# A change to a kernel

A Trainium2 kernel in raw Bass for eight cores. Each change is traced through the code before it is run; then its result is given, and at the end why.

## The inputs

From the reference program:

~~~python
kernel_name = 'mk_flamingo_gated_d1_seqx_r4_6cda47'
~~~

The reference program's inputs, by name, type and shape, before any split over the cores:

~~~text
x: float32 [16, 256, 512]
ctx_2048: float32 [16, 256, 512]
g_xattn: float32 [1]
g_ffn: float32 [1]
L0_xattn_time_decay: float32 [512]
L0_xattn_time_first: float32 [512]
L0_ffn_gate_w: float32 [8, 512]
L0_ffn_wd: float32 [8, 128, 512]
L0_ffn_bd: float32 [8, 128]
L0_ffn_wu: float32 [8, 512, 128]
L0_ffn_bu: float32 [8, 512]
L0_ffn_ws_d: float32 [128, 512]
L0_ffn_bs_d: float32 [128]
L0_ffn_ws_u: float32 [512, 128]
L0_ffn_bs_u: float32 [512]
~~~

## The kernel

This version passes the check below. Parts that the changes do not touch are left out, as marked.

~~~python
import numpy as np
import concourse.bass as bass
from concourse import mybir
from contextlib import ExitStack
B, T, C = 16, 256, 512
NE, BOT = 8, 128
P = 128
CORES = 8
ROWS = B * T // CORES
NT = ROWS // P
TILES_PER_SEQ = T // P
NC = C // P
NH = NE + 1
NG, PER_G = 3, 3
GROUP_H = PER_G * BOT
GROUP = [NE + GROUP_H, GROUP_H, GROUP_H]
GROUP_AT = [0, NC * GROUP[0], NC * (GROUP[0] + GROUP[1])]
WD_COLS = NC * sum(GROUP)
SLOT = P + 1
KB = 64
SPLIT_UP = 2
PLAIN = NG - 1
EPS = 1e-5
O_ID = 0
O_TD = O_ID + P
O_TF = O_TD + NC
O_GX = O_TF + NC
O_IOTA = O_GX + 2
N_SMALL = O_IOTA + NE
def build(nc, x, ctx, smalls, bias_up, bias_down, w_down, w_up, out):
    F32, F32R, U32 = mybir.dt.float32, mybir.dt.float32r, mybir.dt.uint32
    ACT = mybir.ActivationFunctionType
    ALU = mybir.AluOpType
    EXP_TANH, LN_EXP, GELU_TANH = "exp_and_others", "natural_log_exp_and_others", "gelu_and_others"
# ... lines 35 to 38 left out
    with stack:
        def sb(name, shape, dt=F32):
            return stack.enter_context(nc.sbuf_tensor(name, shape, dt))
        def ps(name, shape):
            return stack.enter_context(nc.psum_tensor(name, shape, F32))
        def sem(name):
            return stack.enter_context(nc.semaphore(name))
        wd_raw = sb("wd_raw", [P, WD_COLS])
        wu_raw = sb("wu_raw", [P, NH, C])
        wd_hi = sb("wd_hi", [P, WD_COLS], F32R)
        wd_lo = sb("wd_lo", [P, WD_COLS], F32R)
        wu_hi = sb("wu_hi", [P, NH, C], F32R)
        wu_lo = sb("wu_lo", [P, NH, C], F32R)
        bu_raw = sb("bu_raw", [KB, C])
        bu = sb("bu", [P, C], F32R)
# ... lines 54 to 59 left out
        pk = sb("pk", [P, NT, C])
        cv = sb("cv", [P, NT, C])
        nd = sb("nd", [P, 2, NC, 2, SLOT])
        decay_row = sb("decay_row", [P, NC, 2, SLOT])
        recip = sb("recip", [P, 2, NC, P])
        normed = sb("normed", [P, C])
        n_all = sb("n_all", [P, NC, P])
        n_hi = sb("n_hi", [P, NC, P], F32R)
        n_lo = sb("n_lo", [P, NC, P], F32R)
        act_h = sb("act_h", [P, NG, PER_G, BOT])
        h_all = sb("h_all", [P, NH, P])
        h_hi = sb("h_hi", [P, NH, P], F32R)
        h_lo = sb("h_lo", [P, NH, P], F32R)
# ... lines 73 to 84 left out
        first, both = sb("first", [P, NT, NE]), sb("both", [P, NT, 2, NE])
# ... lines 86 to 88 left out
        down_ps = ps("down_ps", [P, NG, C])
# ... lines 90 to 92 left out
        iota = sm[:, O_IOTA:O_IOTA + NE]
        def wd_at(w, g, c):
            at = GROUP_AT[g] + c * GROUP[g]
            return w[:, at:at + GROUP[g]]
        def wd_pair(w, g, half):
            at, n = GROUP_AT[g] + 2 * half * GROUP[g], 2 * GROUP[g]
            return w[:, at:at + n]
        def group_bias(g):
            at = sum(GROUP[:g])
            return bd[:, at:at + GROUP[g]]
        HALVES, WHOLE = [(0, 2), (2, NC)], [(0, NC)]
        PARTS = [HALVES] + [WHOLE] * (NT - 1)
        CUTS = [HALVES] * (NT - 1) + [WHOLE]
        def count_to(of, t, part=-1):
            before = sum(len(q) for q in of[:t])
            return before + (len(of[t]) if part < 0 else part + 1)
        def parts_to(t, part=-1):
            return count_to(PARTS, t, part)
        def cuts_to(t, part=-1):
            return count_to(CUTS, t, part)
        def low_to(t, g):
            return NG * (t - SPLIT_UP) + g + 1
        small_in, bu_in, bd_in = sem("small_in"), sem("bu_in"), sem("bd_in")
        x_in = [sem(f"x_in{t}") for t in range(NT)]
        ctx_in = [sem(f"ctx_in{t}") for t in range(NT)]
        wd_in = [sem(f"wd_in{g}") for g in range(NG)]
        wu_in = [sem(f"wu_in{g}") for g in range(NG)]
        out_done = [sem(f"out_done{t}") for t in range(NT)]
        wd_hi_done, wd_lo_done = sem("wd_hi_done"), sem("wd_lo_done")
        wu_hi_done, wu_neg_done = sem("wu_hi_done"), sem("wu_neg_done")
        wu_lo_done = [sem(f"wu_lo_done{g}") for g in range(NG)]
        bu_zero, bu_hi_done, bu_done = sem("bu_zero"), sem("bu_hi_done"), sem("bu_done")
        bd_zero, bd_hi_done, bd_lo_done, bd_done = sem("bd_zero"), sem("bd_hi_done"), sem("bd_lo_done"), sem("bd_done")
        pm_done, comb_zero, parts_zero = sem("pm_done"), sem("comb_zero"), sem("parts_zero")
        u_split, tanh_done, tg_done = sem("u_split"), sem("tanh_done"), sem("tg_done")
# ... lines 128 to 134 left out
        sc_done, carry_done, scan_done, nd_done = sem("sc_done"), sem("carry_done"), sem("scan_done"), sem("nd_done")
        ln_done, r0_done, dr_done, r1_done = sem("ln_done"), sem("r0_done"), sem("dr_done"), sem("r1_done")
        y_done, yT_done, x1_done = sem("y_done"), sem("yT_done"), sem("x1_done")
        bn2_done, mv2_done, ve2_done = sem("bn2_done"), sem("mv2_done"), sem("ve2_done")
        rs2_done = sem("rs2_done")
        norm_done, normT_done = sem("norm_done"), sem("normT_done")
        n_all_done, n_hi_done, n_lo_done = sem("n_all_done"), sem("n_hi_done"), sem("n_lo_done")
        down_done, gate_step, th_done = sem("down_done"), sem("gate_step"), sem("th_done")
        parts_step, combT_sb = sem("parts_step"), sem("combT_sb")
        gelu_done, scale_done, hT_done = sem("gelu_done"), sem("scale_done"), sem("hT_done")
        h_out_done, h_lo_done = sem("h_out_done"), sem("h_lo_done")
        up_done, fin_done = sem("up_done"), sem("fin_done")
        GS = 8
        block = stack.enter_context(nc.Block())
        @block.sync
        def _(sp):
            def load_x(t):
                sp.dma_start(xs[:, t, :], x_d[t]).then_inc(x_in[t], 16)
            def load_ctx(t):
                sp.dma_start(cv[:, t, :], ctx_d[t]).then_inc(ctx_in[t], 16)
            def load_down(g):
                at = slice(GROUP_AT[g], GROUP_AT[g] + NC * GROUP[g])
                sp.dma_start(wd_raw[:, at], w_down[:, at]).then_inc(wd_in[g], 16)
            def load_up(g):
                at = slice(PER_G * g, PER_G * (g + 1))
                sp.dma_start(wu_raw[:, at, :].rearrange("p n c -> p (n c)"),
                             w_up[:, PER_G * g * C:PER_G * (g + 1) * C]).then_inc(wu_in[g], 16)
            load_x(0)
            sp.dma_start(sm[:, :], smalls).then_inc(small_in, 16)
            load_ctx(0)
            load_x(1)
            load_ctx(1)
            sp.dma_start(bd_raw[:, :], bias_down).then_inc(bd_in, 16)
            load_down(0)
            load_x(2)
            load_down(1)
            load_down(2)
            load_ctx(2)
            for g in range(NG):
                load_up(g)
            sp.dma_start(bu_raw[:, :], bias_up).then_inc(bu_in, 16)
            load_x(3)
            load_ctx(3)
            for t in range(NT):
                sp.wait_ge(fin_done, t + 1)
                sp.dma_start(out_d[t], xs[:, t, :]).then_inc(out_done[t], 16)
            for t in range(NT):
                sp.wait_ge(out_done[t], 16)
        @block.tensor
        def _(pe):
            def keep_warm(n):
                for _ in range(n):
                    nc.tensor.matmul(up_ps[:, 0:P], ident, ident, start=True, stop=True)
            def front_part(t, half, k):
                src = (cv, pk)[k]
                for c in (2 * half, 2 * half + 1):
                    last = nc.tensor.transpose(front_ps[:, c, k, :], src[:, t, c * P:(c + 1) * P], ident)
                return last
            def transpose_first():
                for half in range(2):
                    pe.wait_ge(p_done, half + 1)
                    front_part(0, half, 1)
                for half in range(2):
                    pe.wait_ge(pv_done, half + 1)
                    front_part(0, half, 0).then_inc(pT_done, 1)
            def transpose_front(t, half):
                pe.wait_ge(nd_done, NC * (t - 1) + 2 * half + 2)
                pe.wait_ge(pv_done, parts_to(t))
                front_part(t, half, 1)
                front_part(t, half, 0).then_inc(pT_done, 1)
            def transpose_y(t):
                if t >= 1:
                    pe.wait_ge(gelu_done, NG * (t - 1) + 2)
                for part, (a, b) in enumerate(CUTS[t]):
                    pe.wait_ge(y_done, cuts_to(t, part))
                    for c in range(a, b):
                        last = nc.tensor.transpose(down_ps[:, 1, c * P:(c + 1) * P], nd[:, t % 2, c, 0, 0:P], ident)
                last.then_inc(yT_done, 1)
            def transpose_normed(t):
                pe.wait_ge(norm_done, t + 1)
                if t >= 1:
                    pe.wait_ge(gelu_done, NG * (t - 1) + 3)
                for c in range(NC):
                    last = nc.tensor.transpose(down_ps[:, 2, c * P:(c + 1) * P], normed[:, c * P:(c + 1) * P], ident)
                last.then_inc(normT_done, 1)
            def add_bias(g):
                nc.tensor.matmul(down_ps[:, g, 0:GROUP[g]], pm[:, :], group_bias(g), start=False, stop=True) \
                    .then_inc(down_done, 1)
            def down_plain(t, g):
                acc = down_ps[:, g, 0:GROUP[g]]
                pe.wait_ge(wd_in[g], 16)
                pe.wait_ge(n_all_done, 1)
                for c in range(NC):
                    if c == NC // 2:
                        transpose_h(t, 0)
                    nc.tensor.matmul(acc, n_all[:, c, :], wd_at(wd_raw, g, c), start=(c == 0), stop=False)
                add_bias(g)
            def down_high(t, g):
                acc = down_ps[:, g, 0:GROUP[g]]
                if t >= 1:
                    pe.wait_ge(gelu_done, NG * (t - 1) + g + 1)
                if g == 0 and t >= 1:
                    pe.wait_ge(gate_step, GS * (t - 1) + 1)
                if g == 1:
                    pe.wait_ge(x1_done, t + 1)
                if g == 2:
                    pe.wait_ge(n_lo_done, t + 1)
                if t < 2:
                    pe.wait_ge(wd_hi_done, 2 * g + 2)
                for c in range(NC):
                    pe.wait_ge(n_hi_done, parts_to(t, c // 2 if len(PARTS[t]) > 1 else 0))
                    nc.tensor.matmul(acc, n_hi[:, c, :], wd_at(wd_hi, g, c), start=(c == 0), stop=False)
            def down_low(t, g):
                acc = down_ps[:, g, 0:GROUP[g]]
                pe.wait_ge(n_lo_done, t + 1)
                for c in range(NC):
                    nc.tensor.matmul(acc, n_lo[:, c, :], wd_at(wd_hi, g, c), start=False, stop=False)
                for c in range(NC):
                    if t >= 1 and g == NG - 1 and c == NC // 2:
                        transpose_h(t, 0)
                    if t < 2:
                        pe.wait_ge(wd_lo_done, NC * g + c + 1)
                    nc.tensor.matmul(acc, n_hi[:, c, :], wd_at(wd_lo, g, c), start=False, stop=False)
                if t == 0 and g == 0:
                    pe.wait_ge(bd_done, 32)
                    pe.wait_ge(pm_done, 2)
                add_bias(g)
            def transpose_h(t, g):
                j = NG * t + g
                pe.wait_ge(scale_done, j + 1)
                if j >= 2:
                    pe.wait_ge(h_out_done, j - 1)
                    if (j - 2) // NG >= SPLIT_UP:
                        pe.wait_ge(h_lo_done, low_to((j - 2) // NG, (j - 2) % NG))
                for i in range(PER_G):
                    last = nc.tensor.transpose(hT_ps[:, j % 2, i * P:(i + 1) * P], act_h[:, g, i, :], ident)
                last.then_inc(hT_done, 1)
            def transpose_shares(t):
                pe.wait_ge(parts_step, 2 * t + 2)
                pe.wait_ge(h_out_done, NG * t + 1)
                if t >= SPLIT_UP:
                    pe.wait_ge(h_lo_done, low_to(t, 0))
                nc.tensor.transpose(hT_ps[0:KB, t % 2, GROUP_H:GROUP_H + P],
                                    parts[:, t, :, :].rearrange("p k e -> p (k e)").bitcast(F32),
                                    ident)
            def add_shares(t):
                pe.wait_ge(combT_sb, t + 1)
                if t == 0:
                    pe.wait_ge(bu_done, 1)
                nc.tensor.matmul(up_ps[:, :], combT[:, :], bu[:, :], start=False, stop=False)
            def up_plain(t, i):
                g = i // PER_G
                pe.wait_ge(h_out_done, NG * t + g + 1)
                if i == 0 and t >= 1:
                    pe.wait_ge(fin_done, t)
                if t == 0:
                    pe.wait_ge(wu_in[g], 16)
                if i == NH - 1:
                    add_shares(t)
                mm = nc.tensor.matmul(up_ps[:, :], h_all[:, i, :], wu_raw[:, i, :], start=(i == 0), stop=(i == NH - 1))
                if i % PER_G == PER_G - 1:
                    mm.then_inc(up_done, 1)
# ... lines 297 to 316 left out
                last.then_inc(up_done, 1)
            pe.wait_ge(small_in, 16)
            keep_warm(4)
            transpose_first()
            keep_warm(26)
            transpose_y(0)
            keep_warm(9)
            transpose_normed(0)
            down_high(0, 0)
            down_high(0, 1)
            down_low(0, 0)
            transpose_front(1, 0)
            transpose_front(1, 1)
            down_low(0, 1)
            down_plain(0, 2)
            transpose_h(0, 1)
            for i in range(PER_G):
                up_plain(0, i)
            transpose_shares(0)
            transpose_h(0, 2)
            up_plain(0, 3)
# ... lines 338 to 374 left out
        def _(act):
            def exp_k(t):
                act.wait_ge(nm1_done, t + 1)
                for a, b in PARTS[t]:
                    nc.scalar.activation(pk[:, t, a * P:b * P], xs[:, t, a * P:b * P], ACT.Exp,
                                         bias=nm1[:, t:t + 1], scale=rs1[:, t:t + 1]).then_inc(p_done, 1)
            def decay_rows(half):
                at = slice(2 * half, 2 * half + 2)
                nc.scalar.activation(decay_row[:, at, :, 1:SLOT],
                                     decay[:, at].unsqueeze(2).unsqueeze(3).to_broadcast([P, 2, 2, P]),
                                     ACT.Copy).then_inc(decay_row_done, 1)
            def scan_copy(t, half):
                if t >= 2:
                    act.wait_ge(y_done, cuts_to(t - 2))
                    act.wait_ge(carry_done, t)
                act.wait_ge(pT_done, 2 * t + half + 1)
                for c in (2 * half, 2 * half + 1):
                    nc.scalar.activation(nd[:, t % 2, c, :, 1:SLOT], front_ps[:, c, :, :],
                                         ACT.Copy, scale=s_old[:, c:c + 1]).then_inc(sc_done, 1)
            def reciprocals(t, part):
                a, b = CUTS[t][part]
                act.wait_ge(nd_done, NC * t + b)
                if t >= 2:
                    act.wait_ge(y_done, cuts_to(t - 2))
                nc.scalar.activation(recip[:, t % 2, a:b, :], nd[:, t % 2, a:b, 1, 0:P], ACT.Ln).then_inc(ln_done, 1)
                act.wait_ge(ln_done, cuts_to(t, part))
                nc.scalar.activation(recip[:, t % 2, a:b, :], recip[:, t % 2, a:b, :], ACT.Exp,
                                     scale=-1.0).then_inc(r0_done, 1)
            def norm_hi(t):
                act.wait_ge(normT_done, t + 1)
                if t >= 1:
                    act.wait_ge(down_done, NG * t)
                for a, b in PARTS[t]:
                    nc.scalar.activation(n_hi[:, a:b, :].rearrange("p c n -> p (c n)"),
                                         down_ps[:, 2, a * P:b * P], ACT.Copy).then_inc(n_hi_done, 1)
            def norm_whole():
                act.wait_ge(n_lo_done, 1)
                nc.scalar.activation(n_all[:, :, :].rearrange("p c n -> p (c n)"), down_ps[:, 2, :],
                                     ACT.Copy).then_inc(n_all_done, 1)
            def gelu(t, g):
                j = NG * t + g
                act.wait_ge(down_done, j + 1)
                if t >= 1:
                    act.wait_ge(hT_done, j - NG + 1)
                if g == 0:
                    act.wait_ge(gate_step, GS * t + 1)
                at = GROUP[g] - GROUP_H
                nc.scalar.activation(act_h[:, g, :, :].rearrange("p i b -> p (i b)"), down_ps[:, g, at:at + GROUP_H],
                                     ACT.Gelu).then_inc(gelu_done, 1)
            def gate_tanh(t):
                act.wait_ge(gate_step, GS * t + 3)
                nc.scalar.activation(th[:, t:t + 1], gap[:, t:t + 1], ACT.Tanh, scale=-0.5).then_inc(th_done, 1)
            def h_out(t, g):
                j = NG * t + g
                act.wait_ge(hT_done, j + 1)
                to = h_all if t < SPLIT_UP else h_hi
                if t not in (0, SPLIT_UP):
                    act.wait_ge(up_done, j - NG + 1)
                nc.scalar.activation(to[:, PER_G * g:PER_G * (g + 1), :].rearrange("p i n -> p (i n)"),
                                     hT_ps[:, j % 2, 0:GROUP_H], ACT.Copy).then_inc(h_out_done, 1)
            def shares_copy(t):
                act.wait_ge(hT_done, NG * t + NG)
                if t >= 1:
                    act.wait_ge(up_done, NG * t)
                else:
                    act.wait_ge(comb_zero, 1)
                nc.scalar.activation(combT[0:KB, :], hT_ps[0:KB, t % 2, GROUP_H:GROUP_H + P],
                                     ACT.Copy).then_inc(combT_sb, 1)
            def down_high(g, half):
                act.wait_ge(wd_in[g], 16)
                nc.scalar.activation(wd_pair(wd_hi, g, half), wd_pair(wd_raw, g, half),
                                     ACT.Copy).then_inc(wd_hi_done, 1)
            def place_bias(k, half, ready):
                act.wait_ge(ready, 1)
                nc.scalar.dma_start(bd[k:k + 1, NE:].rearrange("o (n b) -> o n b", b=BOT).bitcast(F32),
                                    half[:, :].bitcast(F32)).then_inc(bd_done, 16)
            def up_high(i):
                act.wait_ge(wu_in[i // PER_G], 16)
                nc.scalar.activation(wu_hi[:, i, :], wu_raw[:, i, :], ACT.Copy).then_inc(wu_hi_done, 1)
            def up_negate(i):
                act.wait_ge(wu_in[i // PER_G], 16)
                nc.scalar.activation(wu_lo[:, i, :], wu_raw[:, i, :], ACT.Copy, scale=-1.0).then_inc(wu_neg_done, 1)
            nc.scalar.preload_act_table_set(EXP_TANH)
            act.wait_ge(small_in, 16)
# ... lines 459 to 462 left out
            act.wait_ge(u_split, 2)
            nc.scalar.activation(s_old[:, :], s_old[:, :], ACT.Exp, scale=-1.0).then_inc(scales_done, 1)
            act.wait_ge(decay_step, 1)
            nc.scalar.activation(decay[:, :], rate[:, :], ACT.Exp, scale=-1.0).then_inc(decay_step, 1)
            nc.scalar.activation(s_new[:, :], s_new[:, :], ACT.Exp).then_inc(scales_done, 1)
            act.wait_ge(decay_step, 2)
# ... lines 469 to 473 left out
            act.wait_ge(bd_in, 16)
            nc.scalar.activation(bd_hi[:, :], bd_raw[:, :], ACT.Copy).then_inc(bd_hi_done, 1)
            reciprocals(0, 0)
            down_high(0, 0)
            reciprocals(0, 1)
            down_high(0, 1)
            act.wait_ge(bd_zero, 1)
            place_bias(0, bd_hi, bd_hi_done)
            place_bias(1, bd_lo, bd_lo_done)
            down_high(1, 0)
            down_high(1, 1)
            norm_hi(0)
            exp_k(1)
            nc.scalar.preload_act_table_set(GELU_TANH)
            norm_whole()
            scan_copy(1, 0)
            scan_copy(1, 1)
            up_high(0)
            up_high(1)
            gelu(0, 0)
            gate_tanh(0)
            gelu(0, 1)
            up_high(2)
            h_out(0, 0)
            up_negate(0)
            gelu(0, 2)
            nc.scalar.preload_act_table_set(LN_EXP)
            h_out(0, 1)
            reciprocals(1, 0)
            reciprocals(1, 1)
            act.wait_ge(bu_in, 16)
            act.wait_ge(bu_zero, 1)
            nc.scalar.activation(bu[0:KB, :], bu_raw[:, :], ACT.Copy).then_inc(bu_hi_done, 1)
            shares_copy(0)
            h_out(0, 2)
            down_high(2, 0)
            down_high(2, 1)
            exp_k(2)
            nc.scalar.preload_act_table_set(GELU_TANH)
            norm_hi(1)
            up_high(3)
            up_negate(1)
            up_negate(2)
            gelu(1, 0)
            gate_tanh(1)
            scan_copy(2, 0)
            scan_copy(2, 1)
            gelu(1, 1)
            up_high(4)
            h_out(1, 0)
            up_high(5)
            gelu(1, 2)
            nc.scalar.preload_act_table_set(LN_EXP)
            h_out(1, 1)
            reciprocals(2, 0)
            reciprocals(2, 1)
            up_negate(3)
            shares_copy(1)
            h_out(1, 2)
            exp_k(3)
            nc.scalar.preload_act_table_set(GELU_TANH)
            up_negate(4)
            up_negate(5)
            norm_hi(2)
            up_high(6)
            up_high(7)
            gelu(2, 0)
            gate_tanh(2)
            scan_copy(3, 0)
            scan_copy(3, 1)
            up_high(8)
            gelu(2, 1)
            h_out(2, 0)
            for i in range(6, NH):
                up_negate(i)
            gelu(2, 2)
            nc.scalar.preload_act_table_set(LN_EXP)
            h_out(2, 1)
            reciprocals(3, 0)
            shares_copy(2)
            h_out(2, 2)
            nc.scalar.preload_act_table_set(GELU_TANH)
            norm_hi(3)
            gelu(3, 0)
            gate_tanh(3)
            gelu(3, 1)
            h_out(3, 0)
            gelu(3, 2)
            h_out(3, 1)
            shares_copy(3)
            h_out(3, 2)
        @block.vector
        def _(dve):
            V = nc.vector
            def measure1(t):
                dve.wait_ge(x_in[t], 16)
                V.bn_stats(bn1[:, t, :], xs[:, t, :]).then_inc(bn1_done, 1)
            def merge1(t):
                dve.wait_ge(bn1_done, t + 1)
                V.bn_aggr(mv1[:, t, :], bn1[:, t, :]).then_inc(mv1_done, 1)
                dve.wait_ge(mv1_done, t + 1)
                V.tensor_scalar(ve1[:, t:t + 1], mv1[:, t, 1:2], EPS, None, ALU.add).then_inc(ve1_done, 1)
            def shift1(t):
                dve.wait_ge(rs1_done, t + 1)
                V.scalar_tensor_tensor(nm1[:, t:t + 1], mv1[:, t, 0:1], -1.0, rs1[:, t:t + 1], ALU.mult,
                                       ALU.mult).then_inc(nm1_done, 1)
            def weigh_ctx(t):
                dve.wait_ge(ctx_in[t], 16)
                for part, (a, b) in enumerate(PARTS[t]):
                    at = slice(a * P, b * P)
                    dve.wait_ge(p_done, parts_to(t, part))
                    V.tensor_tensor(cv[:, t, at], cv[:, t, at], pk[:, t, at], ALU.mult).then_inc(pv_done, 1)
            def carry(t):
                before = nd[:, t % 2, :, :, 0:1]
                if t >= 2:
                    dve.wait_ge(y_done, cuts_to(t - 2))
                if t % TILES_PER_SEQ == 0:
                    V.memset(before, 0.0).then_inc(carry_done, 1)
                else:
                    dve.wait_ge(scan_done, 2 * t)
                    V.tensor_copy(before, nd[:, (t - 1) % 2, :, :, P:SLOT]).then_inc(carry_done, 1)
            def scan(t, half):
                at = slice(2 * half, 2 * half + 2)
                dve.wait_ge(sc_done, NC * t + 2 * half + 2)
                dve.wait_ge(carry_done, t + 1)
                if t == 0:
                    dve.wait_ge(row_zero, 1)
                    dve.wait_ge(decay_row_done, half + 1)
                row = nd[:, t % 2, at, :, :].rearrange("p c k s -> p (c k s)")
                V.tensor_tensor_scan(row, decay_row[:, at, :, :].rearrange("p c k s -> p (c k s)"), row, 0.0,
                                     ALU.mult, ALU.add).then_inc(scan_done, 1)
            def present(t, half):
                dve.wait_ge(scan_done, 2 * t + half + 1)
                if t == 0:
                    dve.wait_ge(scales_done, 2)
                for c in (2 * half, 2 * half + 1):
                    V.scalar_tensor_tensor(nd[:, t % 2, c, :, 0:P], front_ps[:, c, :, :],
                                           s_new[:, c:c + 1], nd[:, t % 2, c, :, 0:P], ALU.mult,
                                           ALU.add).then_inc(nd_done, 1)
            def quotient(t, part):
                a, b = CUTS[t][part]
                r = recip[:, t % 2, a:b, :]
                num, den = nd[:, t % 2, a:b, 0, 0:P], nd[:, t % 2, a:b, 1, 0:P]
                dve.wait_ge(r0_done, cuts_to(t, part))
                V.tensor_tensor(den, den, r, ALU.mult).then_inc(dr_done, 1)
                dve.wait_ge(dr_done, cuts_to(t, part))
                V.scalar_tensor_tensor(r, den, 2.0, r, ALU.subtract, ALU.mult).then_inc(r1_done, 1)
                dve.wait_ge(r1_done, cuts_to(t, part))
                V.tensor_tensor(num, num, r, ALU.mult).then_inc(y_done, 1)
            def residual(t):
                dve.wait_ge(yT_done, t + 1)
                if t == 0:
                    dve.wait_ge(tg_done, 2)
                V.scalar_tensor_tensor(xs[:, t, :], down_ps[:, 1, :], tg[:, 0:1], xs[:, t, :], ALU.mult,
                                       ALU.add).then_inc(x1_done, 1)
            def stats2(t):
                dve.wait_ge(x1_done, t + 1)
                V.bn_stats(bn2[:, t, :], xs[:, t, :]).then_inc(bn2_done, 1)
                dve.wait_ge(bn2_done, t + 1)
                V.bn_aggr(mv2[:, t, :], bn2[:, t, :]).then_inc(mv2_done, 1)
                dve.wait_ge(mv2_done, t + 1)
                V.tensor_scalar(ve2[:, t:t + 1], mv2[:, t, 1:2], EPS, None, ALU.add).then_inc(ve2_done, 1)
            def norm(t):
                dve.wait_ge(rs2_done, t + 1)
                if t >= 1:
                    dve.wait_ge(normT_done, t)
                V.tensor_scalar(normed[:, :], xs[:, t, :], mv2[:, t, 0:1], rs2[:, t:t + 1], ALU.subtract,
                                ALU.mult).then_inc(norm_done, 1)
            def norm_lo(t):
                dve.wait_ge(n_hi_done, parts_to(t))
                if t >= 1:
                    dve.wait_ge(down_done, NG * t)
                V.tensor_tensor(n_lo[:, :, :].rearrange("p c n -> p (c n)"), down_ps[:, 2, :],
                                n_hi[:, :, :].rearrange("p c n -> p (c n)").bitcast(F32),
                                ALU.subtract).then_inc(n_lo_done, 1)
            def routing(t):
                base = GS * t
                dve.wait_ge(down_done, NG * t + 1)
                V.tensor_copy(lg[:, t, :], down_ps[:, 0, 0:NE]).then_inc(gate_step, 1)
                dve.wait_ge(gate_step, base + 1)
                V.max(top[:, t, :], lg[:, t, :]).then_inc(gate_step, 1)
                dve.wait_ge(gate_step, base + 2)
                V.tensor_tensor(gap[:, t:t + 1], top[:, t, 0:1], top[:, t, 1:2], ALU.subtract).then_inc(gate_step, 1)
                V.max_index(topi[:, t, :], top[:, t, :], lg[:, t, :]).then_inc(gate_step, 1)
                dve.wait_ge(gate_step, base + 4)
                V.tensor_scalar(first[:, t, :], iota, topi[:, t, 0:1], None, ALU.is_equal).then_inc(gate_step, 1)
                dve.wait_ge(gate_step, base + 5)
                V.scalar_tensor_tensor(both[:, t, 0, :], iota, topi[:, t, 1:2], first[:, t, :], ALU.is_equal,
                                       ALU.add).then_inc(gate_step, 1)
                V.scalar_tensor_tensor(both[:, t, 1, :], iota, topi[:, t, 1:2], first[:, t, :], ALU.is_equal,
                                       ALU.subtract).then_inc(gate_step, 1)
            def shares(t):
                dve.wait_ge(th_done, t + 1)
                dve.wait_ge(gate_step, GS * t + 7)
                V.scalar_tensor_tensor(share[:, t, 1:NH], both[:, t, 1, :], th[:, t:t + 1], both[:, t, 0, :], ALU.mult,
                                       ALU.add).then_inc(gate_step, 1)
            def down_low(g, c):
                dve.wait_ge(wd_hi_done, 2 * g + c // 2 + 1)
                V.tensor_tensor(wd_at(wd_lo, g, c), wd_at(wd_raw, g, c), wd_at(wd_hi, g, c).bitcast(F32),
                                ALU.subtract).then_inc(wd_lo_done, 1)
            def scale(t, g):
                j = NG * t + g
                dve.wait_ge(gelu_done, j + 1)
                if g == 0:
                    dve.wait_ge(gate_step, GS * t + GS)
                    if t == 0:
                        dve.wait_ge(share0_done, 1)
                V.tensor_tensor(act_h[:, g, :, :], act_h[:, g, :, :],
                                share[:, t, PER_G * g:PER_G * (g + 1)].unsqueeze(2).to_broadcast([P, PER_G, BOT]),
                                ALU.mult).then_inc(scale_done, 1)
            def h_low(t, g):
                j = NG * t + g
                at = slice(PER_G * g, PER_G * (g + 1))
                dve.wait_ge(h_out_done, j + 1)
                V.tensor_tensor(h_lo[:, at, :].rearrange("p i n -> p (i n)"), hT_ps[:, j % 2, 0:GROUP_H],
                                h_hi[:, at, :].rearrange("p i n -> p (i n)").bitcast(F32),
                                ALU.subtract).then_inc(h_lo_done, 1)
            def finish(t):
                dve.wait_ge(up_done, NG * t + NG)
                V.scalar_tensor_tensor(xs[:, t, :], up_ps[:, :], tg[:, 1:2], xs[:, t, :], ALU.mult,
                                       ALU.add).then_inc(fin_done, 1)
            V.memset(bd[:, :].bitcast(F32), 0.0).then_inc(bd_zero, 1)
            V.memset(combT[:, :].bitcast(F32), 0.0).then_inc(comb_zero, 1)
            V.memset(bu[:, :].bitcast(F32), 0.0).then_inc(bu_zero, 1)
            carry(0)
            measure1(0)
# ... lines 700 to 723 left out
            down_low(0, 2)
            down_low(0, 3)
            weigh_ctx(1)
            for c in range(NC):
                down_low(1, c)
            routing(0)
            carry(1)
            scan(1, 0)
            shares(0)
            scale(0, 0)
            present(1, 0)
            scale(0, 1)
            scan(1, 1)
            present(1, 1)
            scale(0, 2)
            measure1(2)
            quotient(1, 0)
            quotient(1, 1)
            merge1(2)
            dve.wait_ge(bu_hi_done, 1)
            V.tensor_tensor(bu[KB // 2:KB, :], bu_raw[KB // 2:KB, :], bu[KB // 2:KB, :].bitcast(F32),
                            ALU.subtract).then_inc(bu_done, 1)
            shift1(2)
            residual(1)
            stats2(1)
            weigh_ctx(2)
            norm(1)
            for c in range(NC):
                down_low(2, c)
            norm_lo(1)
            finish(0)
            routing(1)
            carry(2)
            shares(1)
            scale(1, 0)
            scan(2, 0)
            present(2, 0)
            scale(1, 1)
            scan(2, 1)
            present(2, 1)
            scale(1, 2)
            measure1(3)
            merge1(3)
            quotient(2, 0)
            shift1(3)
            quotient(2, 1)
            residual(2)
            stats2(2)
            weigh_ctx(3)
            norm(2)
            norm_lo(2)
            finish(1)
            routing(2)
            carry(3)
            shares(2)
            scale(2, 0)
            scan(3, 0)
            present(3, 0)
            scale(2, 1)
            h_low(2, 0)
            scan(3, 1)
            present(3, 1)
            scale(2, 2)
            h_low(2, 1)
            quotient(3, 0)
            residual(3)
            h_low(2, 2)
            stats2(3)
            norm(3)
            norm_lo(3)
            finish(2)
            routing(3)
            shares(3)
# ... lines 797 to 804 left out
        def _(pool):
            Q = nc.gpsimd
            def rstd1(t):
                pool.wait_ge(ve1_done, t + 1)
                Q.tensor_tensor(rs1[:, t:t + 1], ve1[:, t:t + 1], mhalf[:, :], ALU.pow).then_inc(rs1_done, 1)
            def rstd2(t):
                pool.wait_ge(ve2_done, t + 1)
                Q.tensor_tensor(rs2[:, t:t + 1], ve2[:, t:t + 1], mhalf[:, :], ALU.pow).then_inc(rs2_done, 1)
            def share_parts(t):
                pool.wait_ge(gate_step, GS * t + GS)
                high = parts[:, t, :, 0:NH]
                Q.tensor_copy(high, share[:, t, :].unsqueeze(1).to_broadcast([P, 2, NH])).then_inc(parts_step, 1)
                pool.wait_ge(parts_step, 2 * t + 1)
                Q.tensor_tensor(parts[:, t, 0, NH:2 * NH], share[:, t, :], parts[:, t, 0, 0:NH].bitcast(F32),
                                ALU.subtract).then_inc(parts_step, 1)
            def up_residue(g):
                at = slice(PER_G * g, PER_G * (g + 1))
                raw, lo = (w[:, at, :].rearrange("p n c -> p (n c)") for w in (wu_raw, wu_lo))
                pool.wait_ge(wu_hi_done, PER_G * (g + 1))
                pool.wait_ge(wu_neg_done, PER_G * (g + 1))
                Q.dma_start(lo, raw, accum_op=ALU.add).then_inc(wu_lo_done[g], 16)
            Q.memset(mhalf[:, :], -0.5).then_inc(mhalf_done, 1)
            Q.memset(decay_row[:, :, :, 0:1], 0.0).then_inc(row_zero, 1)
            Q.memset(pm[:, :].bitcast(F32), 0.0).then_inc(pm_done, 1)
            Q.memset(parts[:, :, :, :].bitcast(F32), 0.0).then_inc(parts_zero, 1)
            Q.memset(share[:, :, 0], 2.0).then_inc(share0_done, 1)
            pool.wait_ge(pm_done, 1)
            Q.memset(pm[0:2, :].bitcast(F32), 1.0).then_inc(pm_done, 1)
            pool.wait_ge(mhalf_done, 1)
            rstd1(0)
            pool.wait_ge(bd_hi_done, 1)
            Q.tensor_tensor(bd_lo[:, :], bd_raw[:, :], bd_hi[:, :].bitcast(F32), ALU.subtract).then_inc(bd_lo_done, 1)
            rstd2(0)
            rstd1(1)
            pool.wait_ge(parts_zero, 1)
            pool.wait_ge(share0_done, 1)
            share_parts(0)
            rstd1(2)
            rstd2(1)
            up_residue(0)
            share_parts(1)
            rstd1(3)
            rstd2(2)
            up_residue(1)
            share_parts(2)
            up_residue(2)
            rstd2(3)
            share_parts(3)
def kernel(x, ctx_2048, g_xattn, g_ffn, L0_xattn_time_decay, L0_xattn_time_first, L0_ffn_gate_w, L0_ffn_wd,
           L0_ffn_bd, L0_ffn_wu, L0_ffn_bu, L0_ffn_ws_d, L0_ffn_bs_d, L0_ffn_ws_u, L0_ffn_bs_u):
    import concourse.bacc as bacc
    from concourse.bass_utils import run_bass_kernel_spmd
    def a(v):
        return np.asarray(v)
    rows = np.concatenate([a(L0_ffn_gate_w), a(L0_ffn_ws_d), a(L0_ffn_wd).reshape(NE * BOT, C)])
    cols = rows.reshape(-1, NC, P).transpose(2, 1, 0)
    at = np.cumsum([0] + GROUP)
    w_down = np.concatenate([cols[:, :, at[g]:at[g + 1]].reshape(P, -1) for g in range(NG)], axis=1)
    wu_all = np.concatenate([a(L0_ffn_ws_u)[None], a(L0_ffn_wu)])
    w_up = np.ascontiguousarray(wu_all.transpose(2, 0, 1).reshape(P, NH * C))
    smalls = np.zeros((P, N_SMALL), np.float32)
    smalls[:, O_ID:O_ID + P] = np.eye(P, dtype=np.float32)
    smalls[:, O_TD:O_TD + NC] = a(L0_xattn_time_decay).reshape(NC, P).T
    smalls[:, O_TF:O_TF + NC] = a(L0_xattn_time_first).reshape(NC, P).T
    smalls[:, O_GX:O_GX + 1] = a(g_xattn)
    smalls[:, O_GX + 1:O_GX + 2] = a(g_ffn)
    smalls[:, O_IOTA:O_IOTA + NE] = np.arange(NE, dtype=np.float32)
    b_up = np.concatenate([a(L0_ffn_bs_u)[None], a(L0_ffn_bu)])
    bias_up = np.zeros((KB, C), np.float32)
    bias_up[0:NH], bias_up[NH:2 * NH], bias_up[KB // 2:KB // 2 + NH] = b_up, b_up, b_up
    bias_down = np.ascontiguousarray(np.concatenate([a(L0_ffn_bs_d)[None], a(L0_ffn_bd)]))
    nc = bacc.Bacc("TRN2", target_bir_lowering=False, num_devices=CORES)
    shared = {"smalls": smalls, "bias_up": bias_up, "bias_down": bias_down, "w_down": w_down, "w_up": w_up}
    x_rows, ctx_rows = a(x).reshape(CORES, ROWS, C), a(ctx_2048).reshape(CORES, ROWS, C)
    per_core = [{"x": np.ascontiguousarray(x_rows[k]), "ctx": np.ascontiguousarray(ctx_rows[k]), **shared}
                for k in range(CORES)]
    aps = [nc.dram_tensor(name, v.shape, mybir.dt.from_np(v.dtype), kind="ExternalInput").ap()
           for name, v in per_core[0].items()]
    out = nc.dram_tensor("out", (ROWS, C), mybir.dt.float32, kind="ExternalOutput").ap()
    build(nc, *aps, out)
    r = run_bass_kernel_spmd(nc, per_core, core_ids=list(range(CORES)))
    return np.concatenate([r.results[k]["out"] for k in range(CORES)]).reshape(B, T, C)
~~~

## The check

Each version is built for the chip and then run in the instruction-level simulator with its race detector on. The run must end, and the outputs must be finite and agree with the reference within bounds. A version can fail by a data race, a semaphore race, a deadlock, NaN or inf, wrong values, a read of memory that it has not written, or a refusal by the build. The simulator fills memory that was never written with NaN and refuses most reads of bytes that still belong to an earlier tile.

## Change 1, to the kernel above

~~~diff
--- before.py
+++ after.py
@@ -18,8 +18,7 @@
 WD_COLS = NC * sum(GROUP)
 SLOT = P + 1
 KB = 64
-SPLIT_UP = 2
-PLAIN = NG - 1
+SPLIT_UP = 3
 EPS = 1e-5
 O_ID = 0
 O_TD = O_ID + P
@@ -63,7 +62,6 @@
         decay_row = sb("decay_row", [P, NC, 2, SLOT])
         recip = sb("recip", [P, 2, NC, P])
         normed = sb("normed", [P, C])
-        n_all = sb("n_all", [P, NC, P])
         n_hi = sb("n_hi", [P, NC, P], F32R)
         n_lo = sb("n_lo", [P, NC, P], F32R)
         act_h = sb("act_h", [P, NG, PER_G, BOT])
@@ -102,7 +100,7 @@
             return bd[:, at:at + GROUP[g]]
         HALVES, WHOLE = [(0, 2), (2, NC)], [(0, NC)]
         PARTS = [HALVES] + [WHOLE] * (NT - 1)
-        CUTS = [HALVES] * (NT - 1) + [WHOLE]
+        CUTS = [HALVES] * NT
         def count_to(of, t, part=-1):
             before = sum(len(q) for q in of[:t])
             return before + (len(of[t]) if part < 0 else part + 1)
@@ -118,7 +116,8 @@
         wd_in = [sem(f"wd_in{g}") for g in range(NG)]
         wu_in = [sem(f"wu_in{g}") for g in range(NG)]
         out_done = [sem(f"out_done{t}") for t in range(NT)]
-        wd_hi_done, wd_lo_done = sem("wd_hi_done"), sem("wd_lo_done")
+        wd_hi_done, wd_lo_done = [sem(f"wd_hi_done{g}") for g in range(NG)], sem("wd_lo_done")
+        wd_neg_done, wd_sum_done = sem("wd_neg_done"), sem("wd_sum_done")
         wu_hi_done, wu_neg_done = sem("wu_hi_done"), sem("wu_neg_done")
         wu_lo_done = [sem(f"wu_lo_done{g}") for g in range(NG)]
         bu_zero, bu_hi_done, bu_done = sem("bu_zero"), sem("bu_hi_done"), sem("bu_done")
@@ -138,7 +137,7 @@
         bn2_done, mv2_done, ve2_done = sem("bn2_done"), sem("mv2_done"), sem("ve2_done")
         rs2_done = sem("rs2_done")
         norm_done, normT_done = sem("norm_done"), sem("normT_done")
-        n_all_done, n_hi_done, n_lo_done = sem("n_all_done"), sem("n_hi_done"), sem("n_lo_done")
+        n_hi_done, n_lo_done = sem("n_hi_done"), sem("n_lo_done")
         down_done, gate_step, th_done = sem("down_done"), sem("gate_step"), sem("th_done")
         parts_step, combT_sb = sem("parts_step"), sem("combT_sb")
         gelu_done, scale_done, hT_done = sem("gelu_done"), sem("scale_done"), sem("hT_done")
@@ -166,13 +165,15 @@
             load_ctx(1)
             sp.dma_start(bd_raw[:, :], bias_down).then_inc(bd_in, 16)
             load_down(0)
+            sp.dma_start(bu_raw[:, :], bias_up).then_inc(bu_in, 16)
+            load_down(2)
             load_x(2)
             load_down(1)
-            load_down(2)
             load_ctx(2)
-            for g in range(NG):
-                load_up(g)
-            sp.dma_start(bu_raw[:, :], bias_up).then_inc(bu_in, 16)
+            load_up(0)
+            load_up(1)
+            sp.wait_ge(down_done, NG)
+            load_up(2)
             load_x(3)
             load_ctx(3)
             for t in range(NT):
@@ -220,15 +221,6 @@
             def add_bias(g):
                 nc.tensor.matmul(down_ps[:, g, 0:GROUP[g]], pm[:, :], group_bias(g), start=False, stop=True) \
                     .then_inc(down_done, 1)
-            def down_plain(t, g):
-                acc = down_ps[:, g, 0:GROUP[g]]
-                pe.wait_ge(wd_in[g], 16)
-                pe.wait_ge(n_all_done, 1)
-                for c in range(NC):
-                    if c == NC // 2:
-                        transpose_h(t, 0)
-                    nc.tensor.matmul(acc, n_all[:, c, :], wd_at(wd_raw, g, c), start=(c == 0), stop=False)
-                add_bias(g)
             def down_high(t, g):
                 acc = down_ps[:, g, 0:GROUP[g]]
                 if t >= 1:
@@ -239,8 +231,8 @@
                     pe.wait_ge(x1_done, t + 1)
                 if g == 2:
                     pe.wait_ge(n_lo_done, t + 1)
-                if t < 2:
-                    pe.wait_ge(wd_hi_done, 2 * g + 2)
+                if t == 0:
+                    pe.wait_ge(wd_hi_done[g], 2)
                 for c in range(NC):
                     pe.wait_ge(n_hi_done, parts_to(t, c // 2 if len(PARTS[t]) > 1 else 0))
                     nc.tensor.matmul(acc, n_hi[:, c, :], wd_at(wd_hi, g, c), start=(c == 0), stop=False)
@@ -250,10 +242,12 @@
                 for c in range(NC):
                     nc.tensor.matmul(acc, n_lo[:, c, :], wd_at(wd_hi, g, c), start=False, stop=False)
                 for c in range(NC):
-                    if t >= 1 and g == NG - 1 and c == NC // 2:
+                    if g == NG - 1 and c == NC // 2:
                         transpose_h(t, 0)
-                    if t < 2:
+                    if t == 0 and g < NG - 1:
                         pe.wait_ge(wd_lo_done, NC * g + c + 1)
+                    elif t == 0 and c == 0:
+                        pe.wait_ge(wd_sum_done, 16)
                     nc.tensor.matmul(acc, n_hi[:, c, :], wd_at(wd_lo, g, c), start=False, stop=False)
                 if t == 0 and g == 0:
                     pe.wait_ge(bd_done, 32)
@@ -320,15 +314,17 @@
             transpose_first()
             keep_warm(26)
             transpose_y(0)
-            keep_warm(9)
+            keep_warm(13)
             transpose_normed(0)
+            keep_warm(2)
             down_high(0, 0)
             down_high(0, 1)
             down_low(0, 0)
             transpose_front(1, 0)
             transpose_front(1, 1)
             down_low(0, 1)
-            down_plain(0, 2)
+            down_high(0, 2)
+            down_low(0, 2)
             transpose_h(0, 1)
             for i in range(PER_G):
                 up_plain(0, i)
@@ -407,10 +403,6 @@
                 for a, b in PARTS[t]:
                     nc.scalar.activation(n_hi[:, a:b, :].rearrange("p c n -> p (c n)"),
                                          down_ps[:, 2, a * P:b * P], ACT.Copy).then_inc(n_hi_done, 1)
-            def norm_whole():
-                act.wait_ge(n_lo_done, 1)
-                nc.scalar.activation(n_all[:, :, :].rearrange("p c n -> p (c n)"), down_ps[:, 2, :],
-                                     ACT.Copy).then_inc(n_all_done, 1)
             def gelu(t, g):
                 j = NG * t + g
                 act.wait_ge(down_done, j + 1)
@@ -443,7 +435,10 @@
             def down_high(g, half):
                 act.wait_ge(wd_in[g], 16)
                 nc.scalar.activation(wd_pair(wd_hi, g, half), wd_pair(wd_raw, g, half),
-                                     ACT.Copy).then_inc(wd_hi_done, 1)
+                                     ACT.Copy).then_inc(wd_hi_done[g], 1)
+            def down_negate(g, half):
+                nc.scalar.activation(wd_pair(wd_lo, g, half), wd_pair(wd_raw, g, half),
+                                     ACT.Copy, scale=-1.0).then_inc(wd_neg_done, 1)
             def place_bias(k, half, ready):
                 act.wait_ge(ready, 1)
                 nc.scalar.dma_start(bd[k:k + 1, NE:].rearrange("o (n b) -> o n b", b=BOT).bitcast(F32),
@@ -480,80 +475,81 @@
             act.wait_ge(bd_zero, 1)
             place_bias(0, bd_hi, bd_hi_done)
             place_bias(1, bd_lo, bd_lo_done)
+            act.wait_ge(bu_in, 16)
+            act.wait_ge(bu_zero, 1)
+            nc.scalar.activation(bu[0:KB, :], bu_raw[:, :], ACT.Copy).then_inc(bu_hi_done, 1)
+            down_high(2, 0)
+            down_negate(2, 0)
+            down_high(2, 1)
+            down_negate(2, 1)
             down_high(1, 0)
+            norm_hi(0)
             down_high(1, 1)
-            norm_hi(0)
             exp_k(1)
             nc.scalar.preload_act_table_set(GELU_TANH)
-            norm_whole()
             scan_copy(1, 0)
             scan_copy(1, 1)
-            up_high(0)
-            up_high(1)
             gelu(0, 0)
             gate_tanh(0)
             gelu(0, 1)
-            up_high(2)
             h_out(0, 0)
-            up_negate(0)
             gelu(0, 2)
             nc.scalar.preload_act_table_set(LN_EXP)
             h_out(0, 1)
             reciprocals(1, 0)
             reciprocals(1, 1)
-            act.wait_ge(bu_in, 16)
-            act.wait_ge(bu_zero, 1)
-            nc.scalar.activation(bu[0:KB, :], bu_raw[:, :], ACT.Copy).then_inc(bu_hi_done, 1)
             shares_copy(0)
             h_out(0, 2)
-            down_high(2, 0)
-            down_high(2, 1)
             exp_k(2)
             nc.scalar.preload_act_table_set(GELU_TANH)
             norm_hi(1)
-            up_high(3)
-            up_negate(1)
-            up_negate(2)
             gelu(1, 0)
             gate_tanh(1)
             scan_copy(2, 0)
             scan_copy(2, 1)
             gelu(1, 1)
-            up_high(4)
             h_out(1, 0)
-            up_high(5)
             gelu(1, 2)
             nc.scalar.preload_act_table_set(LN_EXP)
             h_out(1, 1)
             reciprocals(2, 0)
             reciprocals(2, 1)
-            up_negate(3)
+            up_high(0)
             shares_copy(1)
             h_out(1, 2)
             exp_k(3)
             nc.scalar.preload_act_table_set(GELU_TANH)
-            up_negate(4)
-            up_negate(5)
+            up_negate(0)
             norm_hi(2)
-            up_high(6)
-            up_high(7)
+            up_high(1)
+            up_negate(1)
+            up_high(2)
             gelu(2, 0)
             gate_tanh(2)
             scan_copy(3, 0)
             scan_copy(3, 1)
-            up_high(8)
+            up_negate(2)
             gelu(2, 1)
             h_out(2, 0)
-            for i in range(6, NH):
-                up_negate(i)
+            up_high(3)
             gelu(2, 2)
             nc.scalar.preload_act_table_set(LN_EXP)
             h_out(2, 1)
             reciprocals(3, 0)
+            reciprocals(3, 1)
+            up_negate(3)
             shares_copy(2)
             h_out(2, 2)
             nc.scalar.preload_act_table_set(GELU_TANH)
+            up_high(4)
+            up_negate(4)
+            up_high(5)
+            up_negate(5)
+            for i in range(6, NH):
+                up_high(i)
             norm_hi(3)
+            for i in range(6, NH):
+                up_negate(i)
             gelu(3, 0)
             gate_tanh(3)
             gelu(3, 1)
@@ -668,7 +664,7 @@
                 V.scalar_tensor_tensor(share[:, t, 1:NH], both[:, t, 1, :], th[:, t:t + 1], both[:, t, 0, :], ALU.mult,
                                        ALU.add).then_inc(gate_step, 1)
             def down_low(g, c):
-                dve.wait_ge(wd_hi_done, 2 * g + c // 2 + 1)
+                dve.wait_ge(wd_hi_done[g], c // 2 + 1)
                 V.tensor_tensor(wd_at(wd_lo, g, c), wd_at(wd_raw, g, c), wd_at(wd_hi, g, c).bitcast(F32),
                                 ALU.subtract).then_inc(wd_lo_done, 1)
             def scale(t, g):
@@ -727,35 +723,30 @@
             for c in range(NC):
                 down_low(1, c)
             routing(0)
+            shares(0)
+            scale(0, 0)
             carry(1)
             scan(1, 0)
-            shares(0)
-            scale(0, 0)
             present(1, 0)
             scale(0, 1)
             scan(1, 1)
             present(1, 1)
             scale(0, 2)
-            measure1(2)
             quotient(1, 0)
             quotient(1, 1)
-            merge1(2)
-            dve.wait_ge(bu_hi_done, 1)
-            V.tensor_tensor(bu[KB // 2:KB, :], bu_raw[KB // 2:KB, :], bu[KB // 2:KB, :].bitcast(F32),
-                            ALU.subtract).then_inc(bu_done, 1)
-            shift1(2)
+            measure1(2)
             residual(1)
             stats2(1)
+            merge1(2)
+            norm(1)
+            shift1(2)
+            norm_lo(1)
             weigh_ctx(2)
-            norm(1)
-            for c in range(NC):
-                down_low(2, c)
-            norm_lo(1)
             finish(0)
             routing(1)
-            carry(2)
             shares(1)
             scale(1, 0)
+            carry(2)
             scan(2, 0)
             present(2, 0)
             scale(1, 1)
@@ -763,31 +754,29 @@
             present(2, 1)
             scale(1, 2)
             measure1(3)
+            quotient(2, 0)
             merge1(3)
-            quotient(2, 0)
+            quotient(2, 1)
             shift1(3)
-            quotient(2, 1)
             residual(2)
             stats2(2)
+            norm(2)
             weigh_ctx(3)
-            norm(2)
             norm_lo(2)
             finish(1)
             routing(2)
-            carry(3)
             shares(2)
             scale(2, 0)
+            carry(3)
             scan(3, 0)
             present(3, 0)
             scale(2, 1)
-            h_low(2, 0)
             scan(3, 1)
             present(3, 1)
             scale(2, 2)
-            h_low(2, 1)
             quotient(3, 0)
+            quotient(3, 1)
             residual(3)
-            h_low(2, 2)
             stats2(3)
             norm(3)
             norm_lo(3)
@@ -834,21 +823,29 @@
             rstd1(0)
             pool.wait_ge(bd_hi_done, 1)
             Q.tensor_tensor(bd_lo[:, :], bd_raw[:, :], bd_hi[:, :].bitcast(F32), ALU.subtract).then_inc(bd_lo_done, 1)
+            pool.wait_ge(bu_hi_done, 1)
+            pool.wait_ge(y_done, cuts_to(0))
+            Q.tensor_tensor(bu[KB // 2:KB, :], bu_raw[KB // 2:KB, :], bu[KB // 2:KB, :].bitcast(F32),
+                            ALU.subtract).then_inc(bu_done, 1)
+            pool.wait_ge(bu_done, 1)
             rstd2(0)
             rstd1(1)
+            pool.wait_ge(wd_neg_done, 2)
+            at = slice(GROUP_AT[NG - 1], GROUP_AT[NG - 1] + NC * GROUP[NG - 1])
+            Q.dma_start(wd_lo[:, at], wd_raw[:, at], accum_op=ALU.add).then_inc(wd_sum_done, 16)
             pool.wait_ge(parts_zero, 1)
             pool.wait_ge(share0_done, 1)
             share_parts(0)
+            rstd2(1)
             rstd1(2)
-            rstd2(1)
-            up_residue(0)
             share_parts(1)
             rstd1(3)
             rstd2(2)
+            share_parts(2)
+            up_residue(0)
+            rstd2(3)
             up_residue(1)
-            share_parts(2)
             up_residue(2)
-            rstd2(3)
             share_parts(3)
 def kernel(x, ctx_2048, g_xattn, g_ffn, L0_xattn_time_decay, L0_xattn_time_first, L0_ffn_gate_w, L0_ffn_wd,
            L0_ffn_bd, L0_ffn_wu, L0_ffn_bu, L0_ffn_ws_d, L0_ffn_bs_d, L0_ffn_ws_u, L0_ffn_bs_u):
~~~

### Trace

1. Hunks in order.
 - SPLIT_UP 2→3, PLAIN deleted; `n_all` and `n_all_done` deleted.
 - CUTS becomes halves for all four tiles.
 - `wd_hi_done` becomes one semaphore per group; `wd_neg_done` and `wd_sum_done` are new.
 - SP: `bu_raw` and group 2 of `wd_raw` load earlier; a wait on `down_done` precedes `load_up(2)`.
 - PE: `down_plain` goes; tile 0 group 2 uses `down_high` and `down_low`; `keep_warm` counts change.
 - ACT: `norm_whole` goes, `down_negate` is added, up_high and up_negate move later, `reciprocals(3, 1)` is added.
 - DVE: `down_low(2, c)`, the `bu` residue and `h_low(2, *)` go; `quotient(3, 1)` is added; carry, measure, merge, shift and weigh move.
 - Pool: the `bu` residue and an accumulating DMA into `wd_lo` are added; rstd and up_residue are reordered.

2. Group 2 low weights: who writes `wd_lo` columns of group 2 before PE reads them? ACT `down_high(2, 0)` waits `wd_in[2]`, then `down_negate(2, 0)` writes -raw rounded to F32R; half 1 follows. The two halves cover 4*384 = 1536 columns. Pool waits `wd_neg_done` >= 2, then adds `wd_raw` over the same 1536 columns, leaving raw minus rounded raw. An accumulating DMA must be issued from GpSimd according to the Trainium skill (DMA: Bandwidth & Descriptors), and `Q.dma_start` is. The skill warns that another write between its read and its write is lost; both earlier writers are behind the wait, and no later writer exists. PE waits `wd_sum_done` >= 16 at t=0, g=2, c=0, the full count of a single DMA. Closed.

3. `wd_hi_done`: PE at t=0 waits `wd_hi_done[g]` >= 2 for g = 0, 1, 2. Each gets two ACT increments. DVE waits c//2+1, so 1,1,2,2. Group 2 now converts before group 1, and separate semaphores keep counts unambiguous. `wd_lo_done` reaches 8, and PE waits 1..8 for groups 0 and 1. Dropping the tile 1 waits is covered because PE passed all of them in tile 0.

4. Does `down_high(0, 2)` overwrite bank 2 while it is read? It waits `n_lo_done` >= 1, and `norm_lo` waits for both `norm_hi(0)` parts; the third reader, `norm_whole`, is gone. In `down_low(0, 2)`, c=2 calls `transpose_h(0, 0)`, needing `scale_done` 1. DVE reaches `scale(0, 0)` through `routing(0)` (`down_done` 1) and `shares(0)` (`th_done` 1). ACT reaches `gate_tanh(0)` after `scan_copy(1, *)`, which needs both front transposes; PE issues those after `down_low(0, 0)`. `carry(1)` now follows `scale(0, 0)`, but `scan_copy(1, *)` does not wait on a carry. No cycle.

5. Could SP starve anyone at `sp.wait_ge(down_done, NG)`? Reaching 3 needs weights of the down groups, biases and tile 0 and 1 inputs, all issued before. `wu_raw` group 2 is first wanted by `up_plain(0, 6)`, after that point. `load_x(3)` serves `measure1(3)`, later still. Only PE increments `down_done`. Fine.

6. `bu` residue on Pool: ACT writes `bu[0:64]` after `bu_in` and `bu_zero`, then Pool waits `bu_hi_done` and works on partitions 32..63 of SBUF operands, legal for GpSimd. PE waits `bu_done`. Deadlock question: Pool now waits `y_done` >= 2 ahead of `rstd2(0)`. ACT's `bu` copy follows `place_bias(1, ...)`, whose `bd_lo_done` Pool raises earlier. `rstd2(0)` already depended on tile 0's y through stats2, and `rstd1(1)` already followed it, so no new circular need arises.

7. SPLIT_UP = 3. Tile 2 uses `h_all`; `h_out(2, g)` now waits `up_done` 4+g, that is, tile 1's group g has been consumed. `h_out(3, g)` skips the wait because `h_hi` is then first written. `transpose_h`: the `h_lo_done` wait applies from j=11, value low_to(3, 0) = 1, protecting bank 1 read for j=9. `transpose_shares(3)` also waits 1. For j=8 in bank 0, `h_out_done` >= 7 covers the only reader of j=6. Shares of tile 2 are copied by ACT before `h_out(2, 2)`, and j=10 waits `h_out_done` 9. The PE calls for tiles 1 to 3 and `up` are left out, as is DVE's tail; nothing printed contradicts them.

8. CUTS: cuts_to(3, 0)=7, cuts_to(3)=8. ACT has two `reciprocals(3, *)`, DVE two `quotient(3, *)`; nd_done waits are 14 and 16, both raised before `quotient(3, 0)`. PE loops over CUTS. Both Ln/Exp pairs sit under LN_EXP. Counts agree.

9. DVE tile 1 reorder: `shift1(2)` after `norm(1)` needs `rs1_done` 3. Pool's `rstd2(1)` then `rstd1(2)` need stats2(1) and merge1(2), both earlier. ACT does `exp_k(2)` before `norm_hi(1)`; `norm_lo(1)` follows shift1, so it is reached. `weigh_ctx(2)` after `norm_lo(1)` is safe if PE takes tile 2's fronts after tile 1's first down group, as printed for tile 0; the deciding calls are omitted. For tile 2, `shift1(3)` uses `rstd1(3)`, issued before `rstd2(2)`; `weigh_ctx(3)` needs `exp_k(3)`, ahead of `norm_hi(2)`. Consistent.

10. Upper weights: up_high and up_negate run in index order, so counts 3, 6, 9 mean whole groups. Pool's `up_residue(1)` follows `rstd2(3)`, so it does not hold back `norm(3)`; `up_residue(2)` needs negates 6..8, before `gelu(3, 0)`. `share_parts(3)` then follows. No loop.

11. The added `keep_warm(2)` writes `up_ps` before any real use, and `up_plain(0, 0)` starts with start=True. Harmless.

12. Weighing: no printed fault was found. The riskiest new access is the accumulating DMA into `wd_lo`, closed by `pool.wait_ge(wd_neg_done, 2)` and `pe.wait_ge(wd_sum_done, 16)`. Residual risk lies in the omitted PE schedule against the moved `weigh_ctx(2)` and SPLIT_UP. The forecast is a pass.

Verdict before the run: it passes the check (chance of passing: 83 in 100).

### Result

The version passed the check. It also gave the right result on a Trainium2 chip.

## Why change 1 passed

A near version failed with a data race:

~~~text
RaceCondition: Serialization hazard (Pool instruction with Q7 core 0 reading SBUF partitions 32-47 then Pool instruction with Q7 core 2 reading SBUF partitions 32-47): the earlier instruction is Pool instruction #14 and engine Pool is only synchronized with Pool instructions through #13 when the current instruction issues; two Q7 cores both reading, or both writing, the same 16 SBUF partitions at the same time can corrupt data and hang the Pool engine (seen on trn2 hardware). Make the Pool engine wait for the earlier instruction's completion before it issues the current one.
Earlier instruction:
[cut]
~~~

From that version to this one:

~~~diff
--- before.py
+++ after.py
@@ -828,4 +828,5 @@
             Q.tensor_tensor(bu[KB // 2:KB, :], bu_raw[KB // 2:KB, :], bu[KB // 2:KB, :].bitcast(F32),
                             ALU.subtract).then_inc(bu_done, 1)
+            pool.wait_ge(bu_done, 1)
             rstd2(0)
             rstd1(1)
~~~

The delicate place is the `bu` residue moved to Pool. `Q.tensor_tensor(bu[KB // 2:KB, :], ...)` starts at partition 32, so, with cores counted from the operand's start, Q7 core 0 serves 32-47 and core 1 serves 48-63. The next Pool compute, in `rstd2(0)`, reads `ve2[:, t:t + 1]` from partition 0, so there core 2 reads 32-47.

The Trainium skill's GPSIMD page says consecutive Pool instructions are no barrier between the cores. The deciding rule, that two cores must not both read the same 16 partitions at once, is in the message.

`pool.wait_ge(bu_done, 1)` right after the residue holds Pool until that instruction completes. Without it, the near run reported core 0 then core 2 on partitions 32-47, with Pool "only synchronized" through #13. The message names no source line; its cores and partitions fit the residue followed by `rstd2(0)`, and the repair's one added line, which waits only for the residue's `bu_done`, removed the fault. The wait on `ve2_done` inside `rstd2(0)` does not cover `bu_done`.

On the other side, `pool.wait_ge(y_done, cuts_to(0))` likely orders the earlier full-height `rstd1(0)` before the residue, through tile 0's normalisation; no run removed that line. The passing kernel did this subtraction on Vector, so it had no such Pool neighbours.

The trace in hindsight. The forecast was right, but step 6, which had to decide it, took the residue's partitions 32..63 only as a legality matter. It never compared them with the core split of `rstd2(0)` and never mentioned `pool.wait_ge(bu_done, 1)`. Step 12 called the accumulating DMA the riskiest access, while the near version broke at the residue.

Step 7 (PE schedule, Vector tail) and step 9 (tile 2 fronts) rested on left-out lines, as they say; step 6 also leans on unprinted producers of tile 0's `y_done`. The result settles those doubts for the simulator, and the right chip result supports them for that run.

To carry over. When a Pool compute instruction on operands starting at a nonzero partition is added, map each Q7 core from that start, compare with the Pool instructions before and after it, and find a completion wait wherever two different cores read the same 16 partitions.
